# State-space token generation, attention, and top-4 mixture-of-experts feed-forward layer

A Trainium2 kernel in raw Bass, and a series of changes to it. Each change is traced through the code, then its result is given.

The kernel runs five stages in turn: a state-space stage that writes rows to DRAM, attention over 8 sequences of 257 tokens, a routing stage, an expert stage and an output copy. The routing stage normalizes 2056 tokens, picks four of 32 experts for each, runs the shared expert, and builds `slot_info` and `slot_rows`, which describe slots of 128 rows that each belong to one expert. The expert stage walks 96 slots in 24 trips of four: the sync engine loads expert weights into four `wt` buffers, GpSimd gathers rows and scatters results with an add, and TensorE, ScalarE and VectorE compute in between. All synchronization is by hand: each engine has its own stream inside an `nc.Block()`, and counted semaphores order both the handoffs between engines and dependent instructions on one engine.

## The inputs

The reference program's inputs, by name, type and shape:

~~~text
x: float32 [8, 256, 64, 2]
cls_tok: float32 [1, 1, 512]
L0_tok_log_dt: float32 [256]
L0_tok_B_ri: float32 [256, 64, 2]
L0_tok_inv_A_real: float32 [256, 64]
L0_tok_A_imag: float32 [256, 64]
L0_attn_c_attn_w: float32 [576, 512]
L0_attn_c_attn_b: float32 [576]
L0_attn_c_proj_w: float32 [512, 512]
L0_attn_c_proj_b: float32 [512]
L0_ffn_router_w: float32 [32, 512]
L0_ffn_expert_bias: float32 [32]
L0_ffn_gate_w: float32 [32, 256, 512]
L0_ffn_up_w: float32 [32, 256, 512]
L0_ffn_down_w: float32 [32, 512, 256]
L0_ffn_shared_gate_w: float32 [256, 512]
L0_ffn_shared_up_w: float32 [256, 512]
L0_ffn_shared_down_w: float32 [512, 256]
~~~

## The kernel

This version passes the check below. Parts that the changes do not touch are left out, as marked.

~~~python
from contextlib import ExitStack
import numpy as np
import concourse.bass as bass
from concourse import mybir
NCH = 8
SEQ = 512
DM = 512
HD = 32
EPS = 1e-5
NEXP = 32
FF = 256
ALPHA = 7.0
NT = 17
TOKENS = 128 * (NT - 1) + NCH
SLOTS = TOKENS * 4 // 128 + NEXP
NS = SLOTS + 4
WBUF = 4
def ssm_stage(nc, T):
    f32 = mybir.dt.float32
    ALU = mybir.AluOpType
    ACT = mybir.ActivationFunctionType
    NI = 128
    IC = 16
    CHUNKS = NI // IC
    LB = 64
    LA = SEQ // LB
    AC = LA * NCH
    PW = 9
    with ExitStack() as ctx:
        sb = lambda name, shape, dt=f32: ctx.enter_context(nc.sbuf_tensor(name, shape, dt))
        sem = lambda name: ctx.enter_context(nc.semaphore(name))
# ... lines 32 to 45 left out
        ps = [ctx.enter_context(nc.psum_tensor(f"ssm_ps{n}", [128, IC, LB], f32)) for n in range(2)]
# ... lines 47 to 62 left out
        def _(sp):
            sp.dma_start(par[:], T["ssm_par"]).then_inc(in_ready, 16)
            for p in range(2):
                sp.dma_start(ldt[64 * p:64 * p + 64, :],
                             T["log_dt"][p:p + 1, :].partition_broadcast(64)).then_inc(in_ready, 16)
            sp.dma_start(cri[:], T["c_ri"]).then_inc(in_ready, 16)
            with sp.Fori(0, CHUNKS // 2) as it:
                for n in range(2):
                    sp.wait_ge(k_ready, it * 2 + n + 1)
                    sp.dma_start(T["hs"][:, bass.ds(it * (2 * IC) + n * IC, IC), :], kb[n][:]).then_inc(k_stored[n], 16)
                    sp.wait_ge(k_stored[n], it * 16 + 16)
                    sp.sem_inc(k_free[n], 1)
        @block.scalar
        def _(act):
            for n in range(2):
                act.sem_inc(k_free[n], 1)
                act.sem_inc(ps_free[n], 1)
            with act.Fori(0, CHUNKS // 2) as it:
                for n in range(2):
                    act.wait_ge(prod_ready, it * 2 + n + 1)
                    act.wait_ge(k_free[n], it + 1)
                    nc.scalar.copy(kb[n][:], ps[n][:]).then_inc(k_ready, 1)
                    act.wait_ge(k_ready, it * 2 + n + 1)
                    act.sem_inc(ps_free[n], 1)
        @block.vector
        def _(dve):
            V = nc.vector
            steps = [0]
            def done(ins):
                steps[0] += 1
                ins.then_inc(dve_step, 1)
                dve.wait_ge(dve_step, steps[0])
# ... lines 95 to 151 left out
        def _(pool):
            P = nc.gpsimd
# ... lines 154 to 193 left out
        def _(pe):
            base, v_chunk, q_chunk = z_steps[0], 13, 9
            for n in range(2):
                pe.sem_inc(v_free[n], 1)
                pe.sem_inc(q_free[n], 1)
            with pe.Fori(0, CHUNKS // 2) as it:
                for n in range(2):
                    pe.wait_ge(dve_step, it * (2 * v_chunk) + base + (n + 1) * v_chunk)
                    pe.wait_ge(pool_step, it * (2 * q_chunk) + (n + 1) * q_chunk)
                    pe.wait_ge(ps_free[n], it + 1)
                    pe.sem_inc(turn, 1)
                    for i in range(IC):
                        for p in range(2):
                            h = slice(64 * p, 64 * p + 64)
                            for r in range(2):
                                last = nc.tensor.matmul(ps[n][h, i, :], qb[n][h, r, i, :], vb[n][h, r, i, :],
                                                        start=(r == 0), stop=(r == 1))
                    last.then_inc(prod_ready, 1)
                    pe.wait_ge(prod_ready, it * 2 + n + 1)
                    pe.sem_inc(v_free[n], 1)
                    pe.sem_inc(q_free[n], 1)
def attention_stage(nc, T, H):
    f32, bf16 = mybir.dt.float32, mybir.dt.bfloat16
    ALU, ACT, AX = mybir.AluOpType, mybir.ActivationFunctionType, mybir.AxisListType
    KC = DM // 128
    NB = 2
    STEPS = 2 * NB
    ITERS = NCH // NB
    GROUPS = 4 * STEPS
    NK = 1 + 2 * 128
    CLS = 2 * NCH
    SCALE = float(HD) ** -0.5
# ... lines 226 to 236 left out
    TP = {use: k for k, use in enumerate(tp_order())}
    TP_USES = len(TP) // 2
# ... lines 239 to 246 left out
    QK = {use: k for k, use in enumerate(qk_order())}
    QK_USES = len(QK)
    with ExitStack() as ctx:
        sb = lambda name, shape, dt=f32: ctx.enter_context(nc.sbuf_tensor("at_" + name, shape, dt))
        pb = lambda name, shape, dt=f32: ctx.enter_context(nc.psum_tensor("at_" + name, shape, dt))
        sem = lambda name: ctx.enter_context(nc.semaphore("at_" + name))
# ... lines 253 to 281 left out
        S = [pb(f"S{m}", [128, 512]) for m in range(4)]
# ... lines 283 to 301 left out
        cls_step = sem("cls_step")
        turn, dve_turn, pool_turn = sem("turn"), sem("dve_turn"), sem("pool_turn")
        def transposed(it, use):
            k = TP[use]
            return k % 2, it * TP_USES + k // 2 + 1
        with nc.Block() as block:
            @block.sync
            def _(sp):
                sp.dma_start(ident[:], T["ident"]).then_inc(const_ready, 16)
                sp.dma_start(maskf[:], T["mask"]).then_inc(const_ready, 16)
                sp.dma_start(selh[:], T["selh"]).then_inc(const_ready, 16)
                sp.dma_start(selv[32:48], T["selh"]).then_inc(const_ready, 16)
                sp.dma_start(H[:, CLS, :], T["cls"].partition_broadcast(128)).then_inc(h_ready, 16)
                sp.dma_start(watt[:], T["watt"]).then_inc(w_ready, 16)
                sp.dma_start(bias[:], T["battn"]).then_inc(w_ready, 16)
                sp.dma_start(wo[:], T["wo"]).then_inc(w_ready, 16)
                sp.dma_start(bo[:], T["bo"].partition_broadcast(128)).then_inc(w_ready, 16)
                for t in range(2 * NCH):
                    c, p = t // 2, t % 2
                    src = T["hs"].rearrange("(p a c) i b -> p c i a b", p=2, c=NCH)[p, c]
                    dst = H[:, t, :].rearrange("i (a b) -> i a b", b=src.shape[2])
                    if t >= 4:
                        sp.wait_ge(load[t % 4], 16 * (t // 4))
                        sp.sem_inc(tile_ready, 1)
                    sp.dma_start(dst, src).then_inc(load[t % 4], 16)
                for n in range(4):
                    sp.wait_ge(load[n], 16 * NCH // 2)
                    sp.sem_inc(tile_ready, 1)
                sp.wait_ge(w_ready, 64)
# ... lines 331 to 452 left out
            def _(act):
                A = nc.scalar
# ... lines 455 to 519 left out
            def _(dve):
                V = nc.vector
# ... lines 522 to 621 left out
            def _(pool):
                P = nc.gpsimd
                def inverse_root(slot, count):
                    pool.wait_ge(var_ready, count)
                    P.tensor_tensor(rstd[:, slot:slot + 1], ve[:, slot:slot + 1], power[:], ALU.pow).then_inc(rstd_ready, 1)
                pool.wait_ge(w_ready, 64)
                P.tensor_scalar(bias[:, 0:4], bias[:, 0:4], SCALE, None, ALU.mult).then_inc(pool_step, 2)
                pool.wait_ge(dve_step, 1)
                inverse_root(0, 1)
                pool.sem_inc(pg_read, 2)
                pool.sem_inc(p0_done, 2)
                pool.sem_inc(pv_done, 2)
                with pool.Fori(0, ITERS) as it:
                    def rows(b):
                        for p in range(2):
                            inverse_root(p, it * (2 * NB) + 2 * b + p + 2)
                        for p in range(2):
                            k = it * (2 * NB) + 2 * b + p
                            pool.wait_ge(xn_ready, k + 2)
                            pool.sem_inc(pool_turn, 1)
                            h = H[:, bass.ds(k, 1), :].rearrange("q o d -> q (o d)")
                            P.tensor_tensor(h, h, bo[:], ALU.add).then_inc(hb_ready, 1)
                    rows(0)
                    for g in range(GROUPS):
                        n, j = divmod(g, 4)
                        if g == 2:
                            rows(1)
                        if j == 0:
                            pool.wait_ge(pv_done, it * STEPS + n + 1)
                        pool.wait_ge(exp_done, it * (4 * GROUPS) + 4 * g + 8)
                        pool.sem_inc(pool_turn, 1)
                        P.tensor_copy(r2[:, n % 2, 32 + 4 * j:36 + 4 * j],
                                      pg[:, g % 2, :, 0:1].rearrange("q m o -> q (m o)")).then_inc(p0_done, 1)
def route_stage(nc, T, H, slot_info, slot_rows):
    f32, bf16, i32, u32 = mybir.dt.float32, mybir.dt.bfloat16, mybir.dt.int32, mybir.dt.uint32
    ALU, ACT, AX = mybir.AluOpType, mybir.ActivationFunctionType, mybir.AxisListType
    KC = DM // 128
    FC = FF // 128
    CLS = NT - 1
    GROUPS = [list(range(t, min(t + 4, NT))) for t in range(0, NT, 4)]
    TERMS = 8
    NE = NEXP
    with ExitStack() as ctx:
        sb = lambda name, shape, dt=f32: ctx.enter_context(nc.sbuf_tensor("rt_" + name, shape, dt))
        sem = lambda name: ctx.enter_context(nc.semaphore("rt_" + name))
# ... lines 667 to 670 left out
        iota = sb("iota", [128, 128])
        rowid = sb("rowid", [128, 1])
        isrow = sb("isrow", [128, 1])
        rw = sb("rw", [128, KC, NE])
# ... lines 675 to 688 left out
        L = sb("L", [128, NT, NE])
# ... lines 690 to 703 left out
        rowsel = sb("rowsel", [128, 2, 4, 128], bf16)
        slotsel = sb("slotsel", [128, 2, 4, 2, NS], bf16)
        eqs = sb("eqs", [128, 4, NS])
        info = sb("info", [128, 3, NE])
        infoc = sb("infoc", [128, 2])
# ... lines 709 to 715 left out
        bank = [ctx.enter_context(nc.psum_tensor(f"rt_p{k}", [128, 512], f32)) for k in range(8)]
# ... lines 717 to 727 left out
        probs_ready, mask_ready, rank_full = sem("probs_ready"), sem("mask_ready"), sem("rank_full")
        pos_ready, rowsel_ready, slotsel_ready, table_used = sem("pos_ready"), sem("rowsel_ready"), sem("slotsel_ready"), sem("table_used")
        gu_full, gu_taken, gate_ready, silu_ready, act_ready = (sem(n) for n in ("gu_full", "gu_taken", "gate_ready", "silu_ready", "act_ready"))
        y_full, y_taken, down_done = sem("y_full"), sem("y_taken"), sem("down_done")
        info_ready, row_full, rank_read = sem("info_ready"), sem("row_full"), sem("rank_read")
        with nc.Block() as block:
            @block.sync
            def _(sp):
                for dst, name in ((ident[:], "ident"), (upf[:], "upper"), (iota[:], "iota"), (rowid[:], "rowid"), (isrow[:], "isrow")):
                    sp.dma_start(dst, T[name]).then_inc(in_ready, 16)
                sp.dma_start(rw[:], T["router"]).then_inc(in_ready, 16)
                sp.dma_start(eb[:], T["ebias"].partition_broadcast(128)).then_inc(in_ready, 16)
                sp.dma_start(sgu[:], T["sgu"]).then_inc(w_ready, 16)
                sp.dma_start(sdn[:], T["sdn"]).then_inc(w_ready, 16)
                sp.wait_ge(dve_step, 1)
                sp.dma_start(T["x2"][TOKENS:TOKENS + 128, :], zero[:]).then_inc(zero_done, 16)
                sp.dma_start(T["acc"][TOKENS:TOKENS + 128, :], zero[:, 0:DM]).then_inc(zero_done, 16)
                sp.wait_ge(probs_ready, 1)
                for t in range(NT):
                    n = 128 if t < CLS else TOKENS - 128 * CLS
                    sp.dma_start(T["x2"][128 * t:128 * t + n, :], xa[0:n, t, :]).then_inc(x2_done, 16)
                for t in range(NT):
                    n = 128 if t < CLS else TOKENS - 128 * CLS
                    sp.wait_ge(y_taken, t + 1)
                    sp.dma_start(T["acc"][128 * t:128 * t + n, :], H[0:n, t, :]).then_inc(acc_done, 16)
                sp.wait_ge(zero_done, 32)
                sp.wait_ge(x2_done, 16 * NT)
                sp.wait_ge(acc_done, 16 * NT)
            @block.tensor
            def _(pe):
                M = nc.tensor.matmul
# ... lines 759 to 805 left out
                def table(tiles):
                    for t in tiles:
                        pe.wait_ge(rowsel_ready, t + 1)
                        pe.wait_ge(slotsel_ready, t + 1)
                        for k in range(4):
                            last = M(tab[:, 0:2 * NS], rowsel[:, t % 2, k, :], slotsel[:, t % 2, k].rearrange("p a s -> p (a s)"),
                                     start=(t == 0 and k == 0), stop=(t == NT - 1 and k == 3))
                        last.then_inc(table_used, 1)
# ... lines 814 to 830 left out
                down(1)
                table(range(0, 6))
                gate_up(2)
                down(2)
                table(range(6, 12))
                gate_up(3)
                down(3)
                table(range(12, NT))
                gate_up(4)
                down(4)
                pe.wait_ge(info_ready, 1)
                for k in range(2):
                    last = M(rowp[0:1, 128 * k:128 * k + 128], infoc[:, k:k + 1], ident[:], start=(k == 0), stop=True,
                             skip_group_check=True)
                last.then_inc(row_full, 1)
            @block.scalar
            def _(act):
                A = nc.scalar
                for q, tiles in enumerate(GROUPS):
                    for t in tiles:
                        act.wait_ge(tx_full, t + 1)
                        A.copy(xT[:, :, 128 * t:128 * t + 128], tx[t % 2][:].rearrange("p (k t) -> p k t", k=KC)).then_inc(tx_taken, 1)
                    act.wait_ge(lg_full, q + 1)
                    if q:
                        act.wait_ge(lt_full, q)
                    A.copy(lT[:, 0:128 * len(tiles)], lg[0:NE, 0:128 * len(tiles)]).then_inc(lg_taken, 1)
                    act.wait_ge(lt_full, q + 1)
                    A.copy(L[:, tiles[0]:tiles[-1] + 1, :].rearrange("p t e -> p (t e)"), lt[:, 0:NE * len(tiles)]).then_inc(lt_taken, 1)
                for q, tiles in enumerate(GROUPS):
                    n = 128 * len(tiles)
                    act.wait_ge(gate_ready, q + 1)
                    A.activation(sil[:, :, 0:n], gc[:, :, 0:n], ACT.Silu).then_inc(silu_ready, 1)
            @block.vector
            def _(dve):
                V = nc.vector
                steps = [0]
                def done(ins):
                    steps[0] += 1
                    ins.then_inc(dve_step, 1)
                    dve.wait_ge(dve_step, steps[0])
                def flat(t):
                    return t[:].rearrange("p t e -> p (t e)")
                V.memset(slot_info[:], 0)
                done(V.memset(zero[:], 0.0))
                V.memset(half[:], 0.5)
                V.memset(mhalf[:], -0.5)
                V.memset(onesb[:], 1.0)
                done(V.memset(euler[:], float(np.e)))
                dve.wait_ge(in_ready, 7 * 16)
                V.tensor_copy(upper[:], upf[:])
                for t in range(NT):
                    done(V.bn_stats(st6[:], H[:, t, :]))
                    done(V.bn_aggr(mv[:], st6[:]))
                    V.tensor_scalar(ve[:], mv[:, 1:2], 1.0, EPS, ALU.mult, ALU.add).then_inc(var_ready, 1)
                    dve.wait_ge(rstd_ready, t + 1)
                    V.tensor_scalar(xa[:, t, 0:DM], H[:, t, :], mv[:, 0:1], rstd[:], ALU.subtract, ALU.mult).then_inc(xn_ready, 1)
                    dve.wait_ge(xn_ready, t + 1)
                dve.wait_ge(lt_taken, len(GROUPS))
                e, s, s2, p = (flat(x) for x in w)
                V.scalar_tensor_tensor(out=e, in0=flat(L), scalar=-1.0, in1=flat(L), op0=ALU.mult, op1=ALU.min).then_inc(nabs_ready, 1)
                dve.wait_ge(exp_ready, 1)
                done(V.tensor_scalar(s, e, 2.0, None, ALU.add))
                done(V.reciprocal(s2, s))
                done(V.tensor_tensor(s, e, s2, ALU.mult))
                done(V.tensor_tensor(s2, s, s, ALU.mult))
                done(V.tensor_scalar(p, s2, 1.0 / (2 * TERMS + 1), None, ALU.mult))
                for k in range(TERMS - 1, 0, -1):
                    done(V.scalar_tensor_tensor(out=p, in0=p, scalar=1.0 / (2 * k + 1), in1=s2, op0=ALU.add, op1=ALU.mult))
                done(V.scalar_tensor_tensor(out=p, in0=p, scalar=1.0, in1=s, op0=ALU.add, op1=ALU.mult))
                done(V.tensor_scalar(s, flat(L), 0.0, None, ALU.max))
                V.scalar_tensor_tensor(out=s2, in0=p, scalar=2.0, in1=s, op0=ALU.mult, op1=ALU.add).then_inc(sp_ready, 1)
                dve.wait_ge(score_ready, 1)
                done(V.tensor_tensor(w[0][:], score[:], eb[:].unsqueeze(1).to_broadcast([128, NT, NE]), ALU.add))
                for t in range(NT):
                    V.max(top[:, t, :], w[0][:, t, :]).then_inc(dve_step, 1)
                steps[0] += NT
                dve.wait_ge(dve_step, steps[0])
                for t in range(NT):
                    V.max_index(topi[:, t, :], top[:, t, :], w[0][:, t, :]).then_inc(dve_step, 1)
                steps[0] += NT
                dve.wait_ge(dve_step, steps[0])
                done(V.tensor_copy(topf[:], topi[:]))
                for k in range(4):
                    V.tensor_tensor(pick[:, :, k, :], iota[:, 0:NE].unsqueeze(1).to_broadcast([128, NT, NE]),
                                    topf[:, :, k:k + 1].to_broadcast([128, NT, NE]), ALU.is_equal).then_inc(dve_step, 1)
                steps[0] += 4
                dve.wait_ge(dve_step, steps[0])
                cls_pick = pick[:, CLS].rearrange("p k e -> p (k e)")
                done(V.tensor_scalar(cls_pick, cls_pick, isrow[:], None, ALU.mult))
                V.tensor_tensor(w[1][:], pick[:, :, 0, :], pick[:, :, 1, :], ALU.add)
                done(V.tensor_tensor(w[2][:], pick[:, :, 2, :], pick[:, :, 3, :], ALU.add))
                done(V.tensor_tensor(w[3][:], w[1][:], w[2][:], ALU.add))
                V.tensor_copy(mask[:], w[3][:]).then_inc(mask_ready, 1)
                done(V.tensor_tensor(w[1][:], w[3][:], score[:], ALU.mult))
                done(V.tensor_reduce(out=tsum[:].rearrange("p t o -> p (t o)"), in_=w[1][:], axis=AX.X, op=ALU.add))
                done(V.tensor_scalar(tsum[:], tsum[:], 1e-20, None, ALU.add))
                done(V.reciprocal(tsum[:], tsum[:]))
                V.tensor_tensor(xa[:, :, DM:], w[1][:], tsum[:].to_broadcast([128, NT, NE]), ALU.mult).then_inc(probs_ready, 1)
                def clipped(q):
                    n = 128 * len(GROUPS[q])
                    dve.wait_ge(gu_full, q + 1)
                    if q:
                        dve.wait_ge(silu_ready, q)
                    for c in range(FC):
                        last = V.tensor_scalar(gc[:, c, 0:n], gu[c][:, 0:n], -ALPHA, ALPHA, ALU.max, ALU.min)
                    last.then_inc(gate_ready, 1)
                    for c in range(FC):
                        last = V.tensor_scalar(uc[:, c, 0:n], gu[FC + c][:, 0:n], -ALPHA, ALPHA, ALU.max, ALU.min)
                    last.then_inc(gu_taken, 1)
                    dve.wait_ge(gu_taken, q + 1)
                    dve.wait_ge(silu_ready, q + 1)
                    if q:
                        dve.wait_ge(down_done, q)
                    V.tensor_tensor(actT[:, :, 0:n], sil[:, :, 0:n], uc[:, :, 0:n], ALU.mult).then_inc(act_ready, 1)
                def add_shared(q):
                    for t in GROUPS[q]:
                        dve.wait_ge(y_full, t + 1)
                        V.tensor_tensor(H[:, t, :], H[:, t, :], yb[t % 2][:], ALU.add).then_inc(y_taken, 1)
                def select_slots(tiles):
                    for t in tiles:
                        if t >= 2:
                            dve.wait_ge(table_used, t - 1)
                        done(V.tensor_tensor(eqs[:], iota[:, 0:NS].unsqueeze(1).to_broadcast([128, 4, NS]),
                                             posf[:, 0, t, :].unsqueeze(2).to_broadcast([128, 4, NS]), ALU.is_equal))
                        done(V.tensor_scalar(slotsel[:, t % 2, :, 0, :], eqs[:], rowid[:], None, ALU.mult))
                        V.tensor_scalar(slotsel[:, t % 2, :, 1, :], eqs[:], float(t + 1), None, ALU.mult).then_inc(slotsel_ready, 1)
                        dve.wait_ge(slotsel_ready, t + 1)
                clipped(0)
                dve.wait_ge(rank_full, 1)
                n_, tiles_, end_, tmp_ = cnt[:, 0, :], cnt[:, 1, :], cnt[:, 2, :], cnt[:, 3, :]
                done(V.tensor_copy(n_, rank[1][:, NE:2 * NE]))
                done(V.tensor_scalar(cnti[:], n_, 127.0, None, ALU.add))
                done(V.tensor_scalar(cnti[:], cnti[:], 7, None, ALU.logical_shift_right))
                done(V.tensor_copy(tiles_, cnti[:]))
                src, dst = tiles_, end_
                for k in range(5):
                    d = 1 << k
                    V.tensor_copy(dst[:, 0:d], src[:, 0:d])
                    done(V.tensor_tensor(dst[:, d:], src[:, d:], src[:, :NE - d], ALU.add))
                    src, dst = dst, (tmp_ if dst is end_ else end_)
                end_ = src
                done(V.tensor_tensor(cnt[:, 4, :], end_, tiles_, ALU.subtract))
                done(V.tensor_scalar(cnt[:, 4, :], cnt[:, 4, :], 128.0, None, ALU.mult))
                V.tensor_tensor(w[0][:, 0:NT - 1, :], rank[0][:].rearrange("p (t e) -> p t e", e=NE),
                                cnt[:, 4, :].unsqueeze(1).to_broadcast([128, NT - 1, NE]), ALU.add)
                V.tensor_tensor(w[0][:, NT - 1, :], rank[1][:, 0:NE], cnt[:, 4, :], ALU.add).then_inc(rank_read, 1)
                dve.wait_ge(rank_read, 1)
                for k in range(4):
                    done(V.tensor_tensor(w[1][:], w[0][:], pick[:, :, k, :], ALU.mult))
                    done(V.tensor_reduce(out=pos[:, :, k:k + 1].rearrange("p t o -> p (t o)"), in_=w[1][:], axis=AX.X, op=ALU.add))
                pi = lambda k: posi[:, k, :]
                done(V.tensor_copy(pi(0), pos[:].rearrange("p t k -> p (t k)")))
                V.tensor_scalar(pi(1), pi(0), 7, None, ALU.logical_shift_right)
                done(V.tensor_scalar(pi(2), pi(0), 127, None, ALU.bitwise_and))
                V.tensor_copy(posf[:, 0].rearrange("p t k -> p (t k)"), pi(1))
                done(V.tensor_copy(posf[:, 1].rearrange("p t k -> p (t k)"), pi(2)))
                V.tensor_scalar(posf[:, 0, CLS, :], posf[:, 0, CLS, :], 1.0, isrow[:], ALU.add, ALU.mult).then_inc(dve_step, 1)
                steps[0] += 1
                dve.wait_ge(dve_step, steps[0])
                V.tensor_scalar(posf[:, 0, CLS, :], posf[:, 0, CLS, :], -1.0, None, ALU.add).then_inc(pos_ready, 1)
                dve.wait_ge(pos_ready, 1)
                V.tensor_scalar(info[:, 0, :], end_, rowid[:], None, ALU.is_le)
                done(V.tensor_scalar(info[:, 1, :], tiles_, 0.0, None, ALU.is_gt))
                done(V.tensor_tensor(info[:, 2, :], info[:, 0, :], info[:, 1, :], ALU.mult))
                V.tensor_reduce(out=infoc[:, 0:1], in_=info[:, 0, :], axis=AX.X, op=ALU.add)
                V.tensor_reduce(out=infoc[:, 1:2], in_=info[:, 2, :], axis=AX.X, op=ALU.add).then_inc(info_ready, 1)
                add_shared(0)
                clipped(1)
                add_shared(1)
# ... lines 1000 to 1006 left out
                dve.wait_ge(table_used, NT)
                V.tensor_scalar(tabf[:, 0, :], tab[:, NS:2 * NS], 0.0, None, ALU.is_equal)
                done(V.tensor_scalar(tabf[:, 1, :], tab[:, NS:2 * NS], 128.0, -128.0, ALU.mult, ALU.add))
                done(V.tensor_tensor(tabf[:, 1, :], tabf[:, 1, :], tab[:, 0:NS], ALU.add))
                V.tensor_scalar(ve[:], rowid[:], float(TOKENS + 128), None, ALU.add).then_inc(dve_step, 1)
                steps[0] += 1
                dve.wait_ge(dve_step, steps[0])
# ... lines 1014 to 1018 left out
                dve.wait_ge(row_full, 1)
                V.tensor_scalar(infor[:, 0, :], rowp[0:1, 0:128], float(NE - 1), None, ALU.min)
                done(V.tensor_copy(infor[:, 1, :], rowp[0:1, 128:256]))
                V.memset(infor[:, 2, 0:1], 1.0)
                V.tensor_tensor(infor[:, 2, 1:128], infor[:, 1, 1:128], infor[:, 1, 0:127], ALU.not_equal)
                done(V.tensor_copy(infoi[:], infor[:, 1, :]))
                done(V.tensor_scalar(infoi[:], infoi[:], WBUF - 1, None, ALU.bitwise_and))
                si = slot_info[:].rearrange("o (s f) -> o s f", f=4)
                V.tensor_copy(si[:, :, 0], infor[:, 0, :])
                V.tensor_copy(si[:, :, 1], infor[:, 2, :])
                V.tensor_copy(si[:, :, 2], infoi[:])
            @block.gpsimd
            def _(pool):
                P = nc.gpsimd
                pool.wait_ge(dve_step, 2)
                for t in range(NT):
                    pool.wait_ge(var_ready, t + 1)
                    P.tensor_tensor(rstd[:], ve[:], mhalf[:], ALU.pow).then_inc(rstd_ready, 1)
                flat = lambda x: x[:].rearrange("p t e -> p (t e)")
                pool.wait_ge(nabs_ready, 1)
                P.tensor_tensor(flat(w[0]), euler[:].to_broadcast([128, NT * NE]), flat(w[0]), ALU.pow).then_inc(exp_ready, 1)
                pool.wait_ge(sp_ready, 1)
                P.tensor_tensor(flat(score), flat(w[2]), half[:].to_broadcast([128, NT * NE]), ALU.pow).then_inc(score_ready, 1)
                pool.wait_ge(pos_ready, 1)
                for t in range(NT):
                    if t >= 2:
                        pool.wait_ge(table_used, t - 1)
                    for k in range(4):
                        last = P.tensor_scalar(rowsel[:, t % 2, k, :], iota[:], posf[:, 1, t, k:k + 1], None, ALU.is_equal)
                    last.then_inc(rowsel_ready, 1)
def expert_stage(nc, T, slot_info, slot_rows):
    f32, i32 = mybir.dt.float32, mybir.dt.uint32
    ALU, ACT = mybir.AluOpType, mybir.ActivationFunctionType
    KC = DM // 128
    FC = FF // 128
    UN = 4
    ITERS = SLOTS // UN
    WCOLS = KC * 2 * FF + FC * DM
    assert UN == WBUF and SLOTS % UN == 0
    with ExitStack() as ctx:
        sb = lambda name, shape, dt=f32: ctx.enter_context(nc.sbuf_tensor("ex_" + name, shape, dt))
        sem = lambda name: ctx.enter_context(nc.semaphore("ex_" + name))
        ident = sb("ident", [128, 128])
        wt = sb("wt", [128, WBUF * WCOLS])
        gidx = [sb(f"gidx{n}", [128, 1], i32) for n in range(4)]
        sidx = sb("sidx", [128, 1], i32)
        xg = [sb(f"xg{n}", [128, DM + NEXP]) for n in range(4)]
        share = sb("share", [128, 4])
        xT = [sb(f"xT{n}", [128, KC, 128]) for n in range(2)]
        gc = sb("gc", [128, FF])
        uc = sb("uc", [128, FF])
        sil = sb("sil", [128, FF])
        act_ = sb("act", [128, FF])
        actT = sb("actT", [128, FC, 128])
        ys = [sb(f"ys{n}", [128, DM]) for n in range(2)]
        pb = lambda name: ctx.enter_context(nc.psum_tensor("ex_" + name, [128, 512], f32))
        tx, ta = pb("tx"), pb("ta")
        gu = [pb(f"gu{n}") for n in range(2)]
        yb = [pb(f"y{n}") for n in range(2)]
        ident_ready = sem("ident_ready")
        w_ready = [sem(f"w_ready{n}") for n in range(2)]
        gathered = [sem(f"gathered{n}") for n in range(4)]
        scattered = [sem(f"scattered{n}") for n in range(2)]
        idx_ready, share_ready, sidx_ready, sent = (sem(n) for n in ("idx_ready", "share_ready", "sidx_ready", "sent"))
        tx_full, tx_taken = sem("tx_full"), sem("tx_taken")
        ta_full, ta_taken = sem("ta_full"), sem("ta_taken")
        gu_full, gate_ready, gu_taken, silu_ready, act_ready = (sem(n) for n in ("gu_full", "gate_ready", "gu_taken", "silu_ready", "act_ready"))
        y_full, y_ready = sem("y_full"), sem("y_ready")
        pe_turn, pool_turn, sp_turn = (sem(n) for n in ("pe_turn", "pool_turn", "sp_turn"))
        W_SEED, TX_SEED, GU_SEED, TA_SEED, Y_SEED, SENT_SEED = 4, 2, 1, 1, 2, 2
        with nc.Block() as block:
            @block.sync
            def _(sp):
                sp.dma_start(ident[:], T["ident"]).then_inc(ident_ready, 16)
                def load(slot, n):
                    expert = sp.value_load(slot_info[0:1, bass.ds(slot * 4, 1)], min_val=0, max_val=NEXP - 1)
                    first = sp.value_load(slot_info[0:1, bass.ds(slot * 4 + 1, 1)], min_val=0, max_val=1)
                    buf = sp.value_load(slot_info[0:1, bass.ds(slot * 4 + 2, 1)], min_val=0, max_val=WBUF - 1)
                    sp.dma_start(wt[:, bass.ds(buf * WCOLS, WCOLS)],
                                 T["wexp"][bass.ds(expert, 1), :, :].rearrange("o p n -> p (o n)"),
                                 cond=first).then_inc(w_ready[n % 2], 16)
                load(0, 0)
                sp.sem_inc(y_full, W_SEED)
                with sp.Fori(0, ITERS) as it:
                    for n in range(UN):
                        sp.wait_ge(y_full, it * UN + n - 2 + W_SEED)
                        sp.sem_inc(sp_turn, 1)
                        load(it * UN + n + 1, n + 1)
                        sp.wait_ge(w_ready[n % 2], (it * (UN // 2) + n // 2) * 16 + 16)
                        sp.sem_inc(sp_turn, 1)
                sp.wait_ge(w_ready[0], 16 * (SLOTS // 2 + 1))
            @block.tensor
            def _(pe):
                M = nc.tensor.matmul
                def transpose_rows(n, count):
                    pe.wait_ge(tx_taken, count)
                    pe.sem_inc(pe_turn, 1)
                    for kc in range(KC):
                        last = nc.tensor.transpose(tx[:, 128 * kc:128 * kc + 128], xg[n % 4][:, 128 * kc:128 * kc + 128], ident[:])
                    last.then_inc(tx_full, 1)
                def weights(slot):
                    buf = pe.value_load(slot_info[0:1, bass.ds(slot * 4 + 2, 1)], min_val=0, max_val=WBUF - 1)
                    return pe.snap(buf * WCOLS)
                def gate_up(n, base, chunks):
                    for kc in chunks:
                        last = M(gu[n % 2][:], xT[n % 2][:, kc, :], wt[:, bass.ds(base + kc * 2 * FF, 2 * FF)],
                                 start=(kc == 0), stop=(kc == KC - 1))
                    if kc == KC - 1:
                        last.then_inc(gu_full, 1)
                pe.wait_ge(ident_ready, 16)
                pe.wait_ge(gathered[0], 16)
                transpose_rows(0, 2)
                pe.wait_ge(tx_taken, 3)
                pe.wait_ge(w_ready[0], 16)
                base = weights(0)
                gate_up(0, base, range(KC))
                pe.wait_ge(gathered[1], 16)
                transpose_rows(1, 3)
                with pe.Fori(0, ITERS) as it:
                    base = weights(it * UN)
                    for n in range(UN):
                        s = it * UN + n
                        pe.wait_ge(gathered[(n + 2) % 4], (it + (n + 2) // 4) * 16 + 16)
                        transpose_rows(n + 2, s + 4)
                        pe.wait_ge(w_ready[(n + 1) % 2], (it * (UN // 2) + (n + 1) // 2) * 16 + 16)
                        pe.wait_ge(gu_taken, s + 1)
                        nxt = weights(s + 1)
                        gate_up(n + 1, nxt, range(KC // 2))
                        pe.wait_ge(act_ready, s + 1)
                        pe.wait_ge(ta_taken, s + 1)
                        pe.sem_inc(pe_turn, 1)
                        for c in range(FC):
                            last = nc.tensor.transpose(ta[:, 128 * c:128 * c + 128], act_[:, 128 * c:128 * c + 128], ident[:])
# ... lines 1152 to 1161 left out
            def _(act):
                A = nc.scalar
                act.sem_inc(ta_taken, TA_SEED)
                act.sem_inc(y_ready, Y_SEED)
                act.sem_inc(sent, SENT_SEED)
                with act.Fori(0, ITERS) as it:
                    for n in range(UN):
                        s = it * UN + n
                        act.wait_ge(gate_ready, s + 1)
                        A.activation(sil[:], gc[:], ACT.Silu).then_inc(silu_ready, 1)
                        act.wait_ge(ta_full, s + 1)
                        A.copy(actT[:].rearrange("p c t -> p (c t)"), ta[:, 0:FF]).then_inc(ta_taken, 1)
                        act.wait_ge(y_full, s + 1 + W_SEED)
                        act.wait_ge(sent, s + 1)
                        act.wait_ge(share_ready, s + 1)
                        A.activation(ys[n % 2][:], yb[n % 2][:], ACT.Copy, scale=share[:, n:n + 1]).then_inc(y_ready, 1)
            @block.vector
            def _(dve):
                V = nc.vector
                def take_rows(n, count):
                    dve.wait_ge(tx_full, count)
                    V.tensor_copy(xT[n % 2][:].rearrange("p k t -> p (k t)"), tx[:]).then_inc(tx_taken, 1)
                dve.sem_inc(tx_taken, TX_SEED)
                dve.sem_inc(gu_taken, GU_SEED)
                take_rows(0, 1)
                take_rows(1, 2)
                with dve.Fori(0, ITERS) as it:
                    for n in range(UN):
                        s = it * UN + n
                        dve.wait_ge(gu_full, s + 1)
                        V.tensor_scalar(gc[:], gu[n % 2][:, 0:FF], -ALPHA, ALPHA, ALU.max, ALU.min).then_inc(gate_ready, 1)
                        V.tensor_scalar(uc[:], gu[n % 2][:, FF:2 * FF], -ALPHA, ALPHA, ALU.max, ALU.min).then_inc(gu_taken, 1)
                        dve.wait_ge(gu_taken, s + 2)
                        dve.wait_ge(silu_ready, s + 1)
                        V.tensor_tensor(act_[:], sil[:], uc[:], ALU.mult).then_inc(act_ready, 1)
                        take_rows(n + 2, s + 3)
            @block.gpsimd
            def _(pool):
                P = nc.gpsimd
                def gather(slot, n, count):
                    P.tensor_copy(gidx[n % 4][:], slot_rows[:, bass.ds(slot, 1)]).then_inc(idx_ready, 1)
                    pool.wait_ge(idx_ready, count + 1)
                    pool.sem_inc(pool_turn, 1)
                    P.indirect_dma_start(xg[n % 4][:], None, T["x2"], bass.IndirectOffsetOnAxis(ap=gidx[n % 4][:], axis=0)
                                         ).then_inc(gathered[n % 4], 16)
                def take_share(slot, n):
                    expert = pool.value_load(slot_info[0:1, bass.ds(slot * 4, 1)], min_val=0, max_val=NEXP - 1)
                    P.tensor_copy(share[:, n % 4:n % 4 + 1], xg[n % 4][:, bass.ds(expert + DM, 1)]).then_inc(share_ready, 1)
                for n in range(3):
# ... lines 1211 to 1215 left out
                with pool.Fori(0, ITERS) as it:
                    for n in range(UN):
                        s = it * UN + n
                        pool.wait_ge(y_ready, s + 1 + Y_SEED)
                        pool.sem_inc(pool_turn, 1)
                        P.tensor_copy(sidx[:], slot_rows[:, bass.ds(s, 1)]).then_inc(sidx_ready, 1)
                        pool.wait_ge(sidx_ready, s + 1)
                        pool.sem_inc(pool_turn, 1)
                        P.indirect_dma_start(T["acc"], bass.IndirectOffsetOnAxis(ap=sidx[:], axis=0), ys[n % 2][:], None,
                                             compute_op=ALU.add).then_inc(scattered[n % 2], 16)
                        pool.wait_ge(tx_taken, s + 1 + TX_SEED)
                        pool.wait_ge(share_ready, s + 1)
                        pool.sem_inc(pool_turn, 1)
                        gather(s + 4, n, s + 4)
                        pool.wait_ge(gathered[(n + 3) % 4], (it + (n + 3) // 4) * 16 + 16)
                        pool.sem_inc(pool_turn, 1)
                        take_share(s + 3, n + 3)
                        pool.wait_ge(scattered[n % 2], (it * (UN // 2) + n // 2) * 16 + 16)
# ... lines 1234 to 1236 left out
def output_stage(nc, T):
    with nc.semaphore("out_done") as out_done, nc.Block() as block:
        @block.sync
        def _(sp):
            for c in range(NCH):
                sp.dma_start(T["out"][c, 1:, :], T["acc"][256 * c:256 * c + 256, :]).then_inc(out_done, 16)
            sp.dma_start(T["out"][:, 0, :], T["acc"][256 * NCH:256 * NCH + NCH, :]).then_inc(out_done, 16)
            sp.wait_ge(out_done, 16 * (NCH + 1))
def build(nc, T):
    f32, u32, i32 = mybir.dt.float32, mybir.dt.uint32, mybir.dt.int32
    T["hs"] = nc.dram_tensor("ssm_rows", (128, 128, 64), f32).ap()
    T["x2"] = nc.dram_tensor("x2_rows", (TOKENS + 128, DM + NEXP), f32).ap()
    T["acc"] = nc.dram_tensor("acc_rows", (TOKENS + 128, DM), f32).ap()
    with ExitStack() as ctx:
        slot_info = ctx.enter_context(nc.sbuf_tensor("slot_info", [1, 4 * 128], i32))
        slot_rows = ctx.enter_context(nc.sbuf_tensor("slot_rows", [128, NS], u32))
        ssm_stage(nc, T)
        with nc.sbuf_tensor("H", [128, NT, DM], f32) as H:
            attention_stage(nc, T, H)
            route_stage(nc, T, H, slot_info, slot_rows)
        expert_stage(nc, T, slot_info, slot_rows)
        output_stage(nc, T)
def laid_out(x, cls_tok, L0_tok_log_dt, L0_tok_B_ri, L0_tok_inv_A_real, L0_tok_A_imag, L0_attn_c_attn_w, L0_attn_c_attn_b,
             L0_attn_c_proj_w, L0_attn_c_proj_b, L0_ffn_router_w, L0_ffn_expert_bias, L0_ffn_gate_w, L0_ffn_up_w,
             L0_ffn_down_w, L0_ffn_shared_gate_w, L0_ffn_shared_up_w, L0_ffn_shared_down_w):
    def chunks(a):
        return a.reshape(a.shape[0] // 128, 128, a.shape[1]).transpose(1, 0, 2)
# ... lines 1264 to 1272 left out
    dn = L0_ffn_down_w.reshape(NEXP, DM, FF // 128, 128).transpose(0, 3, 2, 1).reshape(NEXP, 128, -1)
    row, col = np.arange(128)[:, None], np.arange(128)[None, :]
    return {
        "ssm_par": par.reshape(4, 2, 128, 64).transpose(1, 3, 0, 2).reshape(128, 4, 128),
# ... lines 1277 to 1279 left out
        "battn": np.concatenate([b[:DM].reshape(4, 128).T, np.tile(b[k], 4)[:, None], np.tile(b[v], 4)[:, None]], axis=1),
# ... lines 1281 to 1287 left out
        "iota": np.broadcast_to(col, (128, 128)).astype(np.float32),
        "rowid": row.astype(np.float32),
        "isrow": (row < NCH).astype(np.float32),
        "router": chunks(L0_ffn_router_w.T),
# ... lines 1292 to 1296 left out
def kernel(**inputs):
# ... lines 1298 to 1301 left out
    T = {n[3:-5]: nc.dram_tensor(n, a.shape, mybir.dt.from_np(a.dtype), kind="ExternalInput").ap() for n, a in arrays.items()}
    T["out"] = nc.dram_tensor("out_dram", (NCH, 1 + 256, DM), mybir.dt.float32, kind="ExternalOutput").ap()
# ... lines 1304 to 1307 left out
~~~

## The check

Each version is built for the chip and then run in the instruction-level simulator with its race detector on. The run must end, and the outputs must be finite and agree with the reference within bounds. A version can fail by a data race (a PSUM bank conflict among them), a semaphore race, a deadlock, NaN or inf, wrong values, a read of memory that it has not written, or a refusal by the build. The simulator fills memory that was never written with NaN and refuses most reads of bytes that still belong to an earlier tile.

## Change 1, to the kernel above

~~~diff
--- before.py
+++ after.py
@@ -870,7 +870,6 @@
                     dve.wait_ge(dve_step, steps[0])
                 def flat(t):
                     return t[:].rearrange("p t e -> p (t e)")
-                V.memset(slot_info[:], 0)
                 done(V.memset(zero[:], 0.0))
                 V.memset(half[:], 0.5)
                 V.memset(mhalf[:], -0.5)
@@ -952,9 +951,8 @@
                             dve.wait_ge(table_used, t - 1)
                         done(V.tensor_tensor(eqs[:], iota[:, 0:NS].unsqueeze(1).to_broadcast([128, 4, NS]),
                                              posf[:, 0, t, :].unsqueeze(2).to_broadcast([128, 4, NS]), ALU.is_equal))
-                        done(V.tensor_scalar(slotsel[:, t % 2, :, 0, :], eqs[:], rowid[:], None, ALU.mult))
+                        V.tensor_scalar(slotsel[:, t % 2, :, 0, :], eqs[:], rowid[:], None, ALU.mult)
                         V.tensor_scalar(slotsel[:, t % 2, :, 1, :], eqs[:], float(t + 1), None, ALU.mult).then_inc(slotsel_ready, 1)
-                        dve.wait_ge(slotsel_ready, t + 1)
                 clipped(0)
                 dve.wait_ge(rank_full, 1)
                 n_, tiles_, end_, tmp_ = cnt[:, 0, :], cnt[:, 1, :], cnt[:, 2, :], cnt[:, 3, :]
@@ -1084,7 +1082,7 @@
         ta_full, ta_taken = sem("ta_full"), sem("ta_taken")
         gu_full, gate_ready, gu_taken, silu_ready, act_ready = (sem(n) for n in ("gu_full", "gate_ready", "gu_taken", "silu_ready", "act_ready"))
         y_full, y_ready = sem("y_full"), sem("y_ready")
-        pe_turn, pool_turn, sp_turn = (sem(n) for n in ("pe_turn", "pool_turn", "sp_turn"))
+        pe_turn, pool_turn, act_turn = sem("pe_turn"), sem("pool_turn"), sem("act_turn")
         W_SEED, TX_SEED, GU_SEED, TA_SEED, Y_SEED, SENT_SEED = 4, 2, 1, 1, 2, 2
         with nc.Block() as block:
             @block.sync
@@ -1102,10 +1100,8 @@
                 with sp.Fori(0, ITERS) as it:
                     for n in range(UN):
                         sp.wait_ge(y_full, it * UN + n - 2 + W_SEED)
-                        sp.sem_inc(sp_turn, 1)
                         load(it * UN + n + 1, n + 1)
                         sp.wait_ge(w_ready[n % 2], (it * (UN // 2) + n // 2) * 16 + 16)
-                        sp.sem_inc(sp_turn, 1)
                 sp.wait_ge(w_ready[0], 16 * (SLOTS // 2 + 1))
             @block.tensor
             def _(pe):
~~~

It removes the memset of `slot_info`, the waits after the two `slotsel` writes in `select_slots`, and both `sp_turn` increments in the expert loop, declaring `act_turn` instead of `sp_turn`. Two things are to be checked: whether every `slot_info` element that `value_load` reads is still written, and whether both reads of `eqs` are ordered before the next tile's `is_equal` overwrites it.

`si` views `slot_info` as 128 slots of 4 fields, and three `V.tensor_copy` lines write fields 0, 1 and 2 of all 128. `load` reads fields 0 to 2 up to slot 96, `weights` reads field 2 up to slot 96, and `take_share` reads field 0 up to slot 98. Every element read there is still written.

`eqs` is one buffer for all tiles. `done` waits for tile 0's `is_equal`; then two `V.tensor_scalar` instructions read `eqs`. The first signals nothing, the second signals `slotsel_ready`, and the Vector stream waits for neither. At t = 1 the guard `if t >= 2:` is skipped, so the next instruction is the `is_equal` that overwrites `eqs`.

The Trainium skill's page "VectorE: DVE Perf Modes" calls the flush between Vector instructions no data fence and says that an instruction that is not held starts earlier. Nothing therefore places this write behind tile 0's two reads. From t = 2, `table_used` at t - 1 vouches only for tiles through t - 2. The write of `eqs` races with the reads.

Verdict: it fails with a data race.

Result: the version failed with a data race.

~~~text
RaceCondition: Single-core race (core 0)
WRITE(rt_eqs) without proper synchronization with prior op READ(rt_eqs) which is DVE instruction #907, but this WRITE is only synchronized with DVE instructions through #905.
Prior Instruction I-4078 : DVE TensorScalarPtr out=[dt.bfloat16@rt_slotsel_set+100:[[1600, 128], [200, 4], [1, 100]]] in=[dt.float32@rt_eqs_set:[[400, 128], [1, 400]], 1] op0=AluOpType.mult reverse0=False op1=AluOpType.bypass reverse1=False apply_transpose=False is_tensor_scalar_addr=False is_scalar_tensor_tensor=False is_tensor_tensor_scan=False negate_second_output=False  update:S[rt_slotsel_ready]++1
[cut]
~~~

## Change 2, to the kernel above

~~~diff
--- before.py
+++ after.py
@@ -952,9 +952,8 @@
                             dve.wait_ge(table_used, t - 1)
                         done(V.tensor_tensor(eqs[:], iota[:, 0:NS].unsqueeze(1).to_broadcast([128, 4, NS]),
                                              posf[:, 0, t, :].unsqueeze(2).to_broadcast([128, 4, NS]), ALU.is_equal))
-                        done(V.tensor_scalar(slotsel[:, t % 2, :, 0, :], eqs[:], rowid[:], None, ALU.mult))
+                        V.tensor_scalar(slotsel[:, t % 2, :, 0, :], eqs[:], rowid[:], None, ALU.mult)
                         V.tensor_scalar(slotsel[:, t % 2, :, 1, :], eqs[:], float(t + 1), None, ALU.mult).then_inc(slotsel_ready, 1)
-                        dve.wait_ge(slotsel_ready, t + 1)
                 clipped(0)
                 dve.wait_ge(rank_full, 1)
                 n_, tiles_, end_, tmp_ = cnt[:, 0, :], cnt[:, 1, :], cnt[:, 2, :], cnt[:, 3, :]
~~~

In `select_slots`, the first `slotsel` write no longer signals and waits on `dve_step`, and the vector engine no longer waits on `slotsel_ready` after the second. Two things are to be checked: whether both reads of `eqs` are ordered before the next tile's `is_equal` overwrites it, and whether `slotsel_ready` covers both `slotsel` writes when `table` reads them.

`eqs` has one copy, `[128, 4, NS]`, for all 17 tiles. `done` waits for the `is_equal` that writes it, then two `V.tensor_scalar` instructions read it into `slotsel`. The first now carries no signal; the second increments `slotsel_ready`, for which the tensor engine's `table` waits. At t = 1 `if t >= 2:` is false, so the newest count the Vector stream has waited for is that of tile 0's own `is_equal`.

The Trainium skill's page "VectorE: DVE Perf Modes" states that the flush after a Vector instruction is a start-to-start gap, not a data fence. Tile 1's `is_equal` thus overwrites `eqs` with no order behind tile 0's reads. From t = 2, `table_used` at t - 1 covers tile t - 2, not t - 1.

For `slotsel`, `pe.wait_ge(slotsel_ready, t + 1)` meets one increment per tile, carried by the second of the two writes. `clipped` has this form too, with `gate_ready` on the last of two `gc` writes. The fault is the race on `eqs`.

Verdict: it fails with a data race.

Result: the version failed with a data race.

~~~text
RaceCondition: Single-core race (core 0)
WRITE(rt_eqs) without proper synchronization with prior op READ(rt_eqs) which is DVE instruction #908, but this WRITE is only synchronized with DVE instructions through #906.
Prior Instruction I-4079 : DVE TensorScalarPtr out=[dt.bfloat16@rt_slotsel_set+100:[[1600, 128], [200, 4], [1, 100]]] in=[dt.float32@rt_eqs_set:[[400, 128], [1, 400]], 1] op0=AluOpType.mult reverse0=False op1=AluOpType.bypass reverse1=False apply_transpose=False is_tensor_scalar_addr=False is_scalar_tensor_tensor=False is_tensor_tensor_scan=False negate_second_output=False  update:S[rt_slotsel_ready]++1
[cut]
~~~

## Change 3, to the kernel above

~~~diff
--- before.py
+++ after.py
@@ -870,7 +870,6 @@
                     dve.wait_ge(dve_step, steps[0])
                 def flat(t):
                     return t[:].rearrange("p t e -> p (t e)")
-                V.memset(slot_info[:], 0)
                 done(V.memset(zero[:], 0.0))
                 V.memset(half[:], 0.5)
                 V.memset(mhalf[:], -0.5)
~~~

It removes the vector engine's zero fill of `slot_info` at the start of `route_stage`, leaving the later strided copies into `si` as its visible writers. Two things are to be checked: whether those copies write every `slot_info` element that a `value_load` in `expert_stage` reads, and whether the `dve_step` values that other engines wait for still mark the same instructions.

`slot_info` holds 512 elements, and `si` views them as 128 slots of 4 fields. `V.tensor_copy(si[:, :, 0], infor[:, 0, :])` and the two lines after it write fields 0, 1 and 2 of all 128 slots. In `expert_stage`, `load` reads `slot * 4`, `slot * 4 + 1` and `slot * 4 + 2` for slots up to 96, since s ends at 95 and it loads s + 1. `weights` reads field 2 up to slot 96, and `take_share` reads field 0 up to slot 98. Each `value_load` takes one element, so all that these reads touch lies in fields 0 to 2 of slots below 128, which the copies fill.

The removed memset stood outside `done` and carried no `then_inc`, so it added nothing to `dve_step` or to `steps[0]`. Count 1 is still `done(V.memset(zero[:], 0.0))`, which `sp.wait_ge(dve_step, 1)` needs before `zero` is sent to DRAM. Count 2 is still the `euler` memset, issued after `half` and `mhalf`, for which `pool.wait_ge(dve_step, 2)` waits. Every threshold marks the same instruction.

Verdict: it passes the check.

Result: the version passed the check.
